# A change to a kernel

A Trainium2 kernel in raw Bass for eight cores. Each change is traced through the code before it is run; then its result is given, and at the end why.

## The inputs

From the reference program:

~~~python
kernel_name = 'mk_seq_postln_d2_jaxref_1024_3e9da8'
~~~

The reference program's inputs, by name, type and shape, before any split over the cores:

~~~text
L0_attn_x: float32 [8, 2048, 1024]
L0_attn_Wq: float32 [1024, 1024]
L0_attn_Wk: float32 [1024, 1024]
L0_attn_Wv: float32 [1024, 1024]
L0_attn_Wo: float32 [1024, 1024]
L0_attn_bo: float32 [1024]
L0_ffn_w_router: float32 [1024]
L0_ffn_W1: float32 [1024, 4096]
L0_ffn_b1: float32 [4096]
L0_ffn_W2: float32 [4096, 1024]
L0_ffn_b2: float32 [1024]
L1_attn_time_decay: float32 [1024]
L1_attn_time_first: float32 [1024]
L1_attn_time_mix_k: float32 [1024]
L1_attn_time_mix_v: float32 [1024]
L1_attn_time_mix_r: float32 [1024]
L1_attn_Wk: float32 [1024, 1024]
L1_attn_Wv: float32 [1024, 1024]
L1_attn_Wr: float32 [1024, 1024]
L1_attn_Wo: float32 [1024, 1024]
L1_ffn_w_r: float32 [1024, 1]
L1_ffn_b_r: float32 [1]
L1_ffn_W1: float32 [1024, 4096]
L1_ffn_b1: float32 [4096]
L1_ffn_W2: float32 [4096, 1024]
L1_ffn_b2: float32 [1024]
~~~

## The kernel

This version passes the check below. Parts that the changes do not touch are left out, as marked.

~~~python
import math
from contextlib import ExitStack
import numpy as np
import ml_dtypes
import concourse.bass as bass
import concourse.mybir as mybir
from concourse.bass_utils import run_bass_kernel_spmd
F32 = mybir.dt.float32
BF16 = mybir.dt.bfloat16
AF = mybir.ActivationFunctionType
ALU = mybir.AluOpType
AX = mybir.AxisListType
D = 1024
T = 2048
NC = 8
H = 16
HD = 64
FF = 4096
FC = FF // 128
NTT = 4
BF = ml_dtypes.bfloat16
EPS = 1e-5
NT = T // 128
NSEL = T // 2
NS = NSEL // 128
ROW = D + 8
def _slopes16():
    s = 2.0 ** (-0.5)
    return [s ** (i + 1) for i in range(16)]
SEMAPHORES = (
    "cp_in const_set id_in rt_in bo_in blank_in "
    "xb0_in xb1_in xb2_in xb3_in tri_in bsp_in ev_in "
    "wv0_in wv1_in wqk0_in wqk1_in e_set g_mm g_ev "
    "s_mm exp_done masked ctx_mm cx_out inv normed "
    "wo0_in wo1_in xr0_in xr1_in xr2_in xr3_in x_bias wr_in wr_sum "
    "rw_mm z_add z_sq st st_v act_ln r_exp score st_w a_exp x1_done x2_done "
    "x2a_out x2b_out row_mm row_ev cmp_done col_mm g_sum rank rk_done gate_e gate_d gate_r th_mm "
    "idb_set scat xs0_in xs1_in xs2_in xs_cast tp_mm tp_ev w1_0_in w1_1_in w1_2_in w1_3_in up_mm gelu "
    "w2_0_in w2_1_in w2_2_in w2_3_in w2_4_in w2_5_in w2_6_in w2_7_in b2_in dn_mm "
    "sl_b sl_p sl_z sl_sq sl_st sl_v sl_ln sl_r sl_c sl_out back0 back1 "
    "id2_in kvr0_in kvr1_in kvr2_in kvr3_in kvr4_in kvr5_in kvr6_in kvr7_in dec_a mix_set "
    "tt_mm mx_done lerp pr_mm ek er ekv chain den rcp_a rcp rwk "
).split()
class Sems(dict):
    def __getattr__(self, name):
        return self[name]
class Mem:
    pass
class Tally:
    def __init__(self, sem, n):
        self.sem, self.n = sem, n
    def inc(self, instruction):
        instruction.then_inc(self.sem, 1)
        self.n += 1
        return self.n
class Kern:
    def __init__(self):
        self.nc = bass.Bass("TRN2", target_bir_lowering=False)
        self.es = ExitStack()
        self.din = {}
        self.s = Sems()
        for name in SEMAPHORES:
            self.s[name] = self.es.enter_context(self.nc.semaphore("S_" + name))
        self.allocate()
    def dram_in(self, name, shape, dtype=F32):
        self.din[name] = self.nc.dram_tensor(name, shape, dtype, kind="ExternalInput").ap()
        return self.din[name]
    def sb(self, name, shape, dtype=F32, es=None):
        return (es or self.es).enter_context(self.nc.sbuf_tensor(name, shape, dtype))
    def allocate(self):
        nc, sb = self.nc, self.sb
        self.xT = self.dram_in("xT", [D, T]).rearrange("(c p) t -> c p t", p=128)
        self.cpack = self.dram_in("cpack", [128, 160])
        self.wqd = self.dram_in("Wqh", [NC, 128, 1024])
        self.wkd = self.dram_in("Wkh", [NC, 128, 1024])
        self.wvd = self.dram_in("Wvh", [2, 128, NC * 512])
        self.wod = self.dram_in("Woh", [2, 128, NC * 512])
        self.trid = self.dram_in("tri", [128, 128], BF16)
        self.bspd = self.dram_in("biasp", [128, 2 * STEEP * 16])
        self.evd = self.dram_in("keyscale", [128, 16 * H])
        self.w1d = [self.dram_in(f"W1g{i}", [NC, 128, 4 * 1024]) for i in range(2)]
        self.w2d = [self.dram_in(f"W2g{i}", [NC, 128, 4 * 1024]) for i in range(2)]
        self.ktd = self.dram_in("KTh", [128, NC * 1024])
        self.vtd = self.dram_in("VTh", [128, NC * 1024])
        self.rtd = self.dram_in("RTh", [128, NC * 1024])
        self.otd = self.dram_in("OTh", [128, NC * 1024])
        self.xrd = self.dram_in("xrows", [T, ROW])
        self.bod = self.dram_in("bo_row", [1, D])
        self.wrd = [self.dram_in(f"wr_row{n}", [1, D]) for n in range(2)]
        self.b2d = [self.dram_in(f"b2_row{n}", [1, D]) for n in range(2)]
        self.blankd = self.dram_in("blank", [1, ROW])
        self.idfd = self.dram_in("eye", [128, 128])
        self.rtd_ = self.dram_in("rank_tables", [128, 144])
        self.XS = [nc.dram_tensor(f"XS{n}", [NSEL, ROW], F32, kind="Internal").ap() for n in range(2)]
        self.X2 = nc.dram_tensor("X2", [T, D], F32, kind="Internal").ap()
        self.y = nc.dram_tensor("y", [T, D], F32, kind="ExternalOutput").ap()
        self.NEXT = [self.X2, self.y]
        self.CP = sb("CP", [128, 160])
        self.EPSC = sb("EPSC", [128, 2])
        self.ONE = sb("ONE", [128, 1], BF16)
        self.IDF = sb("IDF", [128, 128])
        self.SL = [self.es.enter_context(nc.psum_tensor(f"SL{i}", [128, 1024], F32))[:] for i in range(2)]
        self.P = [self.SL[i // 2][:, (i % 2) * 512:(i % 2) * 512 + 512] for i in range(4)]
        self.CX = self.es.enter_context(nc.psum_tensor("CX", [128, 1024], F32))[:]
        self.P += [self.CX[:, 0:512], self.CX[:, 512:1024]]
        with ExitStack() as a:
            self.TP = [a.enter_context(nc.psum_tensor(f"TP{i}", [128, 1024], BF16))[:] for i in range(2)]
        self.P += [self.es.enter_context(nc.psum_tensor(f"P{i}", [128, 512], F32))[:] for i in range(6, 8)]
        self.PAIR = [self.SL[0], self.SL[1], self.CX]
        with ExitStack() as a:
            sb("pad0", [128, 6 * ROW], F32, a)
            self.CXS = [sb(f"CXS{i}", [128, 1024], F32, a)[:] for i in range(2)]
            sb("pad1", [128, 16], F32, a)
            vtlo = sb("VTLO", [128, 4 * 16 * 256], BF16, a)
        with ExitStack() as a:
            self.ROWS = sb("ROWS", [128, NT * ROW], F32, a)[:].rearrange("p (t d) -> p t d", d=ROW)
        with ExitStack() as a:
            self.W2A = sb("W2A", [128, FC * D], BF16, a)[:]
        sb("REGION_A", [128, NT * ROW])
        with ExitStack() as a:
            self.W1A = [sb(f"W1A{i}", [128, 4096], BF16, a)[:] for i in range(4)]
        with ExitStack() as a:
            m = self.SLOT = Mem()
            m.XP = [sb(f"XP{i}", [128, D], F32, a)[:] for i in range(2)]
            m.OUT = [sb(f"OUTs{i}", [128, D], F32, a)[:] for i in range(2)]
            m.BG = sb("BG", [128, D], F32, a)[:]
            m.JS = sb("JS", [128, D], BF16, a)[:]
            m.ST = [sb(f"slst{i}", [128, 12], F32, a)[:] for i in range(2)]
            m.IDX = sb("IDX", [128, NS], mybir.dt.int32, a)[:]
        with ExitStack() as a:
            m = self.R = Mem()
            m.XK = sb("XK", [128, 3 * NC * 512], BF16, a)[:].rearrange("p (i c t) -> p i c t", i=3, c=NC)
            m.MX = [sb(f"MX{i}", [128, 512], F32, a)[:] for i in range(4)]
        self.XBA = sb("XB", [128, NC * T], BF16)
        self.XB = [self.XBA[:, c * T:(c + 1) * T] for c in range(NC)]
        with ExitStack() as a:
            vthi = sb("VTHI", [128, 4 * 16 * 256], BF16, a)
            self.VT = [vtlo, vthi]
            self.VT4 = [v[:].rearrange("p (h t a d) -> p h t a d", h=4, t=16, a=4) for v in self.VT]
            self.PB = [sb(f"PBt{i}", [128, 1024], BF16, a)[:] for i in range(4)]
            self.REC = sb("REC", [64, 1024], F32, a)
            self.TRI = sb("TRI", [128, 128], BF16, a)
            self.BSP = sb("BSP", [128, 2 * STEEP * 16], F32, a)
            self.EV = sb("EV", [128, 16 * H], F32, a)
            self.BO = sb("BO", [128, D], F32, a)[:]
            self.WQK = sb("WQK", [128, 4096], BF16, a)
            qk = [sb(f"QK{i}", [128, 2 * T], BF16, a) for i in range(2)]
            self.QT = [q[:, 0:T] for q in qk]
            self.KT = [q[:, T:2 * T] for q in qk]
            self.WO = [self.WQK[:], qk[0][:]]
            self.CTX = [sb(f"CTX{c}", [128, T], BF16, a) for c in range(4)]
            with ExitStack() as b:
                self.WV = [sb(f"WV{i}", [128, 4096], BF16, b)[:] for i in range(2)]
            self.CTX += [sb(f"CTX{c}", [128, T], BF16, a) for c in range(4, NC)]
        with ExitStack() as a:
            m = self.ROUTE = Mem()
            m.WR = sb("WR", [128, D], F32, a)[:]
            m.TWICE = [sb(f"TWICE{i}", [128, D], F32, a)[:] for i in range(2)]
            m.SROW = sb("SROWB", [128, T], F32, a)[:]
            m.CMP = [sb(f"CMP{i}", [128, T], BF16, a)[:] for i in range(2)]
            m.JW = sb("JW", [128, D], BF16, a)[:]
            m.JQ = sb("JQ", [128, D], BF16, a)[:]
            m.JE = sb("JE", [128, 128], BF16, a)[:]
            m.SUM = sb("stSUM", [128, NT], F32, a)[:]
            m.ZW = sb("stZW", [128, NT], F32, a)[:]
            m.SSQ = sb("stSSQ", [128, NT], F32, a)[:]
            m.M = sb("stM", [128, NT], F32, a)[:]
            m.Q = sb("stQ", [128, NT], F32, a)[:]
            m.V = sb("stV", [128, NT], F32, a)[:]
            m.R = sb("stR", [128, NT], F32, a)[:]
            m.B = sb("stB", [128, NT], F32, a)[:]
            m.T1 = sb("stT1", [128, NT], F32, a)[:]
            m.SC = sb("stSC", [128, NT], F32, a)[:]
            m.U = sb("stU", [128, NT], F32, a)[:]
            m.W = sb("stW", [128, NT], F32, a)[:]
            m.A2 = sb("stA2", [128, NT], F32, a)[:]
            m.CGE = sb("stCGE", [128, NT], F32, a)[:]
            m.EQ = sb("stEQ", [128, NT], F32, a)[:]
            m.GS = sb("stGS", [128, NT], F32, a)[:]
            m.E = sb("stE", [128, NT], F32, a)[:]
            m.E1 = sb("stE1", [128, NT], F32, a)[:]
# ... lines 182 to 194 left out
        with ExitStack() as a:
            m = self.R
            m.EE = [sb(f"EE{i}", [128, 1024], F32, a)[:].rearrange("p (i t) -> p i t", i=2) for i in range(3)]
            m.AB = [sb(f"AB{i}", [128, 2 * 513], F32, a)[:].rearrange("p (i t) -> p i t", i=2) for i in range(2)]
            m.ER = [sb(f"ER{i}", [128, 512], F32, a)[:] for i in range(2)]
            m.MX += [sb(f"MX{i}", [128, 512], F32, a)[:] for i in (4, 5)]
            m.CAB = sb("CAB", [128, 2 * NC], F32, a)[:].rearrange("p (c i) -> p c i", i=2)
            m.CAR = sb("CAR", [128, 2 * NC], F32, a)[:].rearrange("p (b c) -> p b c", b=2)
            m.OMK = sb("OMK", [128, 3 * NC], F32, a)[:]
            m.DEC = sb("DEC", [128, NC], F32, a)[:]
            m.DCOL = sb("DCOL", [128, NC], F32, a)[:]
            m.EU = sb("EU", [128, NC], F32, a)[:]
            m.KVR = [None] * NC
# ... lines 208 to 211 left out
            for c in (0, 1, 2, 3):
                m.KVR[c] = sb(f"KVR{c}", [128, 3 * 1024], BF16, a)[:]
            m.RWK = sb("RWK", [128, NC * T], BF16, a)[:]
STEPS = 40
QT_AT = (0, 4, 12, 24)
STEEP = 3
def step_no(hp, qt, kt):
    return hp * STEPS + QT_AT[qt] + kt
def group_qk(hp, tt, which):
    if hp == 0:
        return 10 * tt + which
    return 40 + (hp - 1) * 8 + 2 * tt + which
def group_v(tile, half):
    return 10 * (tile // 4) + 2 + 2 * (tile % 4) + half
GROUPS = 40 + 7 * 8
# ... lines 227 to 318 left out
def attn_scalar(e, k):
    s = k.s
    e.wait_ge(s.ev_in, 16)
    for tile in range(16):
        for half in range(2):
            e.activation(k.VT4[half][:, :, tile, 1:4:2, :],
                         k.EV[:, tile * 16 + half * 8:tile * 16 + half * 8 + 8].rearrange(
                             "p (h b) -> p h b", b=2).unsqueeze(3).to_broadcast([128, 4, 2, 64]),
                         AF.Identity).then_inc(s.e_set, 1)
    e.wait_ge(s.bsp_in, 16)
    e.wait_ge(s.const_set, 3)
    def invert(m):
        e.wait_ge(s.cx_out, m + 1)
        if m > 0:
            e.wait_ge(s.normed, 2 * m)
        e.activation(k.REC[:], k.CXS[m % 2][64:128, :], AF.Ln).then_inc(s.inv, 1)
        e.wait_ge(s.inv, 2 * m + 1)
        e.activation(k.REC[:], k.REC[:], AF.Exp, scale=-1.0).then_inc(s.inv, 1)
# ... lines 337 to 358 left out
def attn_vector(e, k):
    s, P = k.s, k.P
    e.wait_ge(s.ev_in, 16)
    def evict(g):
# ... lines 363 to 369 left out
        else:
            tile, half = 4 * (g // 10) + (r - 2) // 2, r % 2
            ev = k.EV[:, tile * 16 + half * 8:tile * 16 + half * 8 + 8]
            e.tensor_tensor(k.VT4[half][:, :, tile, 0:3:2, :],
                            P[6 + g % 2].rearrange("p (h b d) -> p h b d", b=2, d=64),
                            ev.rearrange("p (h b) -> p h b", b=2).unsqueeze(3).to_broadcast([128, 4, 2, 64]),
                            ALU.mult).then_inc(s.g_ev, 1)
    def take_out(m):
        hp, qt = m // NTT, m % NTT
        e.wait_ge(s.ctx_mm, step_no(hp, qt, 4 * qt + 3) + 1)
        if m >= 2:
            e.wait_ge(s.normed, 2 * (m - 1))
        e.tensor_copy(k.CXS[m % 2], k.CX).then_inc(s.cx_out, 1)
    def normalise(m):
        hp, q0 = m // NTT, (m % NTT) * 512
        e.wait_ge(s.cx_out, m + 1)
        e.wait_ge(s.inv, 2 * m + 2)
        for i in range(2):
            e.tensor_tensor(k.CTX[hp][64 * i:64 * i + 64, q0:q0 + 512], k.CXS[m % 2][0:64, i * 512:(i + 1) * 512],
                            k.REC[:, i * 512:(i + 1) * 512], ALU.mult).then_inc(s.normed, 1)
    e.wait_ge(s.tri_in, 16)
    tri = k.TRI[:].unsqueeze(1).to_broadcast([128, 2, 128])
    evicted = 0
    for g in range(10):
# ... lines 394 to 414 left out
def attn_gpsimd(e, k):
    s = k.s
    def load_x(tt):
        e.dma_start(out=k.XBA[:].rearrange("p (c t) -> p c t", t=T)[:, :, tt * 512:(tt + 1) * 512],
                    in_=k.xT.rearrange("c p t -> p c t")[:, :, tt * 512:(tt + 1) * 512]
                    ).then_inc(s[f"xb{tt}_in"], 16)
    def load_qk(hp):
        w0 = (hp % 2) * 2048
        sem = s.wqk0_in if hp % 2 == 0 else s.wqk1_in
        e.dma_start(out=k.WQK[:, w0:w0 + 1024], in_=k.wqd[hp]).then_inc(sem, 16)
        e.dma_start(out=k.WQK[:, w0 + 1024:w0 + 2048], in_=k.wkd[hp]).then_inc(sem, 16)
# ... lines 426 to 433 left out
    def add_bias(tiles):
        for t in tiles:
            e.tensor_tensor(k.ROWS[:, t, 0:D], k.ROWS[:, t, 0:D], k.BO, ALU.add).then_inc(s.x_bias, 1)
    for hp in range(2, H // 2):
        e.wait_ge(s.g_mm, 32 if hp == 2 else 40 + (hp - 2) * 8)
# ... lines 439 to 456 left out
def attn_sync(e, k):
    s = k.s
    rows = k.xrd.rearrange("(t p) d -> p t d", p=128)
    e.wait_ge(s.ctx_mm, STEPS)
    e.dma_start(out=k.XS[1], in_=k.blankd.to_broadcast([NSEL, ROW])).then_inc(s.blank_in, 16)
    e.dma_start(out=k.ROWS[:, 0:6, :], in_=rows[:, 0:6, :]).then_inc(s.xr0_in, 16)
    e.wait_ge(s.ctx_mm, 4 * STEPS)
    e.dma_start(out=k.ROWS[:, 8:12, :], in_=rows[:, 8:12, :]).then_inc(s.xr1_in, 16)
    e.dma_start(out=k.ROWS[:, 12:16, :], in_=rows[:, 12:16, :]).then_inc(s.xr2_in, 16)
    e.wait_ge(s.normed, 2 * (H // 2) * NTT)
    e.dma_start(out=k.ROWS[:, 6:8, :], in_=rows[:, 6:8, :]).then_inc(s.xr3_in, 16)
def biased_before(t):
    return t + 1 if t < 6 else t - 1 if t >= 8 else t + 9
def rows_tensor(e, k, n):
    s, m = k.s, k.ROUTE
    w = NT * n
    if n == 0:
        e.wait_ge(s.normed, 2 * (H // 2) * NTT - 2)
        e.wait_ge(s.cx_out, (H // 2) * NTT)
    else:
        e.wait_ge(s.ek, 4 * NC)
        e.wait_ge(s.ekv, 4 * NC)
        e.wait_ge(s.er, 4 * NC)
    e.wait_ge(s.wo0_in, 16 * (n + 1))
    e.wait_ge(s.wo1_in, 16 * (n + 1))
    e.wait_ge(s.id_in, 16)
    for it in range(NT + 4):
        t = it
        if t < NT:
            if n == 0 and t == 12:
                e.wait_ge(s.normed, 2 * (H // 2) * NTT)
            if n == 1 and t % 4 == 0:
                e.wait_ge(s.rwk, 8 * (t // 4 + 1))
            if t >= 3:
                e.wait_ge(s.z_add, w + t - 2)
            for c in range(NC):
                src = k.CTX[c][:, t * 128:t * 128 + 128] if n == 0 else k.R.RWK[:, c * T + t * 128:c * T + t * 128 + 128]
                for half in range(2):
                    out = k.WO[half] if n == 0 else k.R.OT[half]
                    mm = e.matmul(k.PAIR[t % 3][:, half * 512:half * 512 + 512], src,
                                  out[:, c * 512:c * 512 + 512], start=(c == 0), stop=(c == NC - 1))
            mm.then_inc(s.rw_mm, 1)
        t = it - 2
        if 0 <= t < NT:
            e.wait_ge(s.score, w + t + 1)
            if t >= 1:
                e.wait_ge(s.row_ev, w + t)
            e.transpose(k.P[6][:, 0:128], m.SC[:, t:t + 1].to_broadcast([128, 128]),
                        k.IDF[:]).then_inc(s.row_mm, 1)
        t = it - 4
        if 1 <= t < NT:
            e.wait_ge(s.cmp_done, w + t + 1)
            if t >= 2:
                e.wait_ge(s.g_sum, (NT - 1) * n + t - 1)
            for u in range(t):
                mm = e.matmul(k.P[7][:, u:u + 1], m.CMP[t % 2][:, 128 * u:128 * u + 128],
                              k.ONE[:], start=True, stop=True)
            mm.then_inc(s.col_mm, 1)
    if n == 1:
        e.wait_ge(s.rank, 6)
        e.wait_ge(s.row_ev, 2 * NT)
        e.transpose(k.P[6][:, 0:128], m.TC.to_broadcast([128, 128]), k.IDF[:]).then_inc(s.th_mm, 1)
def rows_scalar(e, k, n):
    s, m = k.s, k.ROUTE
    w = NT * n
    ln = Tally(s.act_ln, 2 * w)
    for it in range(NT + 3):
# ... lines 524 to 528 left out
        if 0 <= t < NT:
            e.wait_ge(s.st_w, w + t + 1)
            a2 = ln.inc(e.activation(m.A2[:, t:t + 1], m.W[:, t:t + 1], AF.Ln, bias=k.EPSC[:, 1:2]))
            e.activation(k.ROWS[:, t, 0:D], k.ROWS[:, t, 0:D], AF.Identity, scale=m.R[:, t:t + 1],
                         bias=m.B[:, t:t + 1]).then_inc(s.x1_done, 1)
# ... lines 534 to 542 left out
        if t < NT:
            e.wait_ge(s.st_v, w + t + 1)
            r = ln.inc(e.activation(m.R[:, t:t + 1], m.V[:, t:t + 1], AF.Ln, bias=k.EPSC[:, 0:1]))
            e.wait_ge(s.act_ln, r)
            e.activation(m.R[:, t:t + 1], m.R[:, t:t + 1], AF.Exp, scale=-0.5).then_inc(s.r_exp, 1)
# ... lines 548 to 555 left out
def rows_vector(e, k, n):
# ... lines 557 to 562 left out
    e.memset(m.GS, 0.0)
    e.tensor_reduce(m.SW, m.WR, axis=AX.X, op=ALU.add).then_inc(s.wr_sum, 1)
    e.wait_ge(s.wr_sum, n + 1)
    for it in range(NT + 5):
        t = it
        if t < NT:
            e.wait_ge(s.rw_mm, w + t + 1)
            if n == 0:
                e.wait_ge(s.x_bias, biased_before(t))
            e.scalar_tensor_tensor(k.ROWS[:, t, 0:D], k.PAIR[t % 3], 1.0, k.ROWS[:, t, 0:D], ALU.mult, ALU.add,
                                   accum_out=m.SUM[:, t:t + 1]).then_inc(s.z_add, 1)
        t = it - 1
        if 0 <= t < NT:
            e.wait_ge(s.r_exp, w + t + 1)
            b = st.inc(e.scalar_tensor_tensor(m.B[:, t:t + 1], m.M[:, t:t + 1], -1.0, m.R[:, t:t + 1],
                                              ALU.mult, ALU.mult))
            u = st.inc(e.tensor_tensor(m.U[:, t:t + 1], m.V[:, t:t + 1], m.R[:, t:t + 1], ALU.mult))
            e.wait_ge(s.st, b)
            if n == 0:
                t1 = st.inc(e.tensor_tensor(m.T1[:, t:t + 1], m.B[:, t:t + 1], m.SW, ALU.mult))
            else:
                t1 = st.inc(e.tensor_scalar(m.T1[:, t:t + 1], m.B[:, t:t + 1], m.SW, k.CP[:, 144:145],
                                            ALU.mult, ALU.add))
            e.wait_ge(s.st, u)
            e.tensor_tensor(m.W[:, t:t + 1], m.U[:, t:t + 1], m.R[:, t:t + 1], ALU.mult).then_inc(s.st_w, 1)
            e.wait_ge(s.st, t1)
            e.scalar_tensor_tensor(m.SC[:, t:t + 1], m.ZW[:, t:t + 1], m.R[:, t:t + 1], m.T1[:, t:t + 1],
                                   ALU.mult, ALU.add).then_inc(s.score, 1)
        t = it
        if t < NT:
            e.wait_ge(s.z_add, w + t + 1)
            mean = st.inc(e.tensor_scalar(m.M[:, t:t + 1], m.SUM[:, t:t + 1], 1.0 / D, None, ALU.mult))
            e.scalar_tensor_tensor(m.JW, k.ROWS[:, t, 0:D], 1.0, m.WR, ALU.mult, ALU.mult,
                                   accum_out=m.ZW[:, t:t + 1])
            e.wait_ge(s.st, mean)
            q = st.inc(e.tensor_tensor(m.Q[:, t:t + 1], m.M[:, t:t + 1], m.M[:, t:t + 1], ALU.mult))
            e.wait_ge(s.z_sq, w + t + 1)
            e.wait_ge(s.st, q)
# ... lines 601 to 603 left out
        if 0 <= t < NT:
# ... lines 605 to 607 left out
            e.tensor_scalar(m.CMP[t % 2][:, 0:128 * t + 128], m.SROW[:, 0:128 * t + 128], m.SC[:, t:t + 1], None,
                            ALU.is_ge, ALU.add, accum_out=m.CGE[:, t:t + 1])
            if t >= 1:
                e.wait_ge(s.cmp_done, w + t)
# ... lines 612 to 614 left out
        if 1 <= t < NT:
            e.wait_ge(s.col_mm, (NT - 1) * n + t)
            if t >= 2:
                e.wait_ge(s.g_sum, (NT - 1) * n + t - 1)
            e.tensor_tensor(m.GS[:, 0:t], m.GS[:, 0:t], k.P[7][:, 0:t], ALU.add).then_inc(s.g_sum, 1)
    if n == 0:
        e.wait_ge(s.gate_e, 1)
        e.tensor_scalar(m.E1, m.E, 1.0, None, ALU.add).then_inc(s.gate_d, 1)
    e.wait_ge(s.cmp_done, w + NT)
    c1 = rk.inc(e.tensor_tensor(m.CGE, m.CGE, m.EQ, ALU.subtract))
    if n == 0:
        e.wait_ge(s.gate_d, 1)
        e.wait_ge(s.x1_done, NT)
        e.reciprocal(k.ROWS[:, :, D], m.E1).then_inc(s.gate_r, 1)
    e.wait_ge(s.rank, c1)
    c2 = rk.inc(e.tensor_tensor(m.CGE, m.CGE, k.RTAB[:, 128:144], ALU.add))
    e.wait_ge(s.rank, c2)
    e.wait_ge(s.g_sum, (NT - 1) * (n + 1))
    if n == 0:
        e.tensor_tensor(m.RK, m.CGE, m.GS, ALU.subtract).then_inc(s.rk_done, 1)
    else:
        c3 = rk.inc(e.tensor_tensor(m.CGE, m.CGE, m.GS, ALU.subtract))
        e.wait_ge(s.rank, c3)
        rk.inc(e.scalar_tensor_tensor(m.E, m.CGE, NSEL - 1.0, m.SC, ALU.is_equal, ALU.mult, accum_out=m.TC))
        e.wait_ge(s.th_mm, 1)
        c5 = rk.inc(e.tensor_reduce(m.TH, k.P[6][:, 0:128], axis=AX.X, op=ALU.add))
        e.wait_ge(s.rank, c5)
        c6 = rk.inc(e.tensor_scalar(m.E1, m.SC, m.TH, None, ALU.is_gt))
        e.wait_ge(s.rank, c6)
        c7 = rk.inc(e.scalar_tensor_tensor(m.E1, m.E1, -2.0 * T, m.CGE, ALU.mult, ALU.add))
        e.wait_ge(s.rank, c7)
        e.tensor_scalar(m.RK, m.E1, 2.0 * T, None, ALU.add).then_inc(s.rk_done, 1)
def rows_sync(e, k, n):
    s, m = k.s, k.ROUTE
    if n == 0:
        e.wait_ge(s.cx_out, (H // 2) * NTT)
    else:
        e.wait_ge(s.rwk, 4 * NC)
    e.dma_start(out=k.RTAB[:], in_=k.rtd_).then_inc(s.rt_in, 16)
    e.dma_start(out=m.WR, in_=k.wrd[n].to_broadcast([128, D])).then_inc(s.wr_in, 16)
    out = k.NEXT[n].rearrange("(t p) d -> t p d", p=128)
    for t in range(NT):
        e.wait_ge(s.x2_done, NT * n + t + 1)
        e.dma_start(out=out[t], in_=m.TWICE[t % 2]).then_inc(s.x2a_out if t % 2 == 0 else s.x2b_out, 16)
def slots_gpsimd(e, k, n):
# ... lines 660 to 663 left out
    else:
        e.wait_ge(s.x1_done, 2 * NT)
        e.wait_ge(s.id2_in, 16)
        e.wait_ge(s.blank_in, 16)
    for t in range(NT):
# ... lines 669 to 673 left out
    def load_w2(g):
        e.dma_start(out=k.W2A[:, g * 4096:(g + 1) * 4096], in_=k.w2d[n][g]).then_inc(s[f"w2_{g}_in"], 16)
# ... lines 676 to 691 left out
def xs_load(k, n, j):
    at = 2 * NS * n + j
    return k.G.XS[at % 3], (k.s.xs0_in, k.s.xs1_in, k.s.xs2_in)[at % 3], 16 * (at // 3 + 1)
def slots_sync(e, k, n):
    s, m = k.s, k.G
    rows = k.XS[n].rearrange("(i p) d -> i p d", p=128)
    e.wait_ge(s.rw_mm, NT * (n + 1))
    e.dma_start(out=m.B2, in_=k.b2d[n].to_broadcast([128, D])).then_inc(s.b2_in, 16)
    e.wait_ge(s.scat, 16 * NT * (n + 1))
    for j in range(2 * NS):
        buf, sem, count = xs_load(k, n, j)
        if j >= NS + 3:
            e.wait_ge(s.sl_p, NS * n + j - NS - 2)
        elif j >= 3:
            e.wait_ge(s.xs_cast, NS * n + j - 2)
        e.dma_start(out=buf, in_=rows[j % NS]).then_inc(sem, 16)
def slots_tensor(e, k, n):
    s, m = k.s, k.G
    w = NS * n
    for i in range(NS):
        e.wait_ge(s.xs_cast, w + i + 1)
        if i == 0:
            e.wait_ge(s.idb_set, n + 1)
            e.wait_ge(s.row_ev, NT * (n + 1))
            e.wait_ge(s.rk_done, n + 1)
        if i >= 2:
            e.wait_ge(s.tp_ev, w + i - 1)
        for c in range(NC):
            mm = e.transpose(k.TP[i % 2][:, c * 128:(c + 1) * 128], m.XS16[i % 2][:, c * 128:(c + 1) * 128], k.IDB[:])
        mm.then_inc(s.tp_mm, 1)
    e.wait_ge(s.tp_ev, w + NS)
    e.wait_ge(s.z_add, NT * (n + 1))
    for f in range(FC):
        g, q = f // 4, f % 4
        if q == 0:
            e.wait_ge(s[f"w1_{g % 4}_in"], 16 * (2 * n + g // 4 + 1))
        if f >= 3:
            e.wait_ge(s.gelu, FC * n + f - 2)
        for c in range(NC):
            for half in range(2):
                mm = e.matmul(k.PAIR[f % 3][:, half * 512:half * 512 + 512],
                              k.W1A[g % 4][:, q * 1024 + c * 128:q * 1024 + c * 128 + 128],
                              m.XST[:, c * NSEL + half * 512:c * NSEL + half * 512 + 512],
                              start=(c == 0), stop=(c == NC - 1))
        mm.then_inc(s.up_mm, 1)
    e.wait_ge(s.gelu, FC * (n + 1))
    for i in range(NS):
        if i >= 3:
            e.wait_ge(s.sl_z, w + i - 2)
        for f in range(FC):
            if i == 0 and f % 4 == 0:
                e.wait_ge(s[f"w2_{f // 4}_in"], 16 * (n + 1))
            for half in range(2):
                mm = e.matmul(k.PAIR[i % 3][:, half * 512:half * 512 + 512],
                              m.H[:, f * NSEL + i * 128:f * NSEL + i * 128 + 128],
                              k.W2A[:, f * D + half * 512:f * D + half * 512 + 512],
                              start=(f == 0), stop=(f == FC - 1))
        mm.then_inc(s.dn_mm, 1)
def slots_vector(e, k, n):
    s, g, m = k.s, k.G, k.SLOT
    w = NS * n
    xst = g.XST.rearrange("p (c t) -> p c t", c=NC)
    def transposed(i):
        e.wait_ge(s.tp_mm, w + i + 1)
        e.tensor_copy(xst[:, :, 128 * i:128 * i + 128],
                      k.TP[i % 2].rearrange("p (c t) -> p c t", c=NC)).then_inc(s.tp_ev, 1)
    e.wait_ge(s.rw_mm, NT * (n + 1))
    e.tensor_copy(k.IDB[:], k.IDF[:]).then_inc(s.idb_set, 1)
    for j in range(NS):
        buf, sem, count = xs_load(k, n, j)
        e.wait_ge(sem, count)
        if j >= 2:
            e.wait_ge(s.tp_mm, w + j - 1)
        e.tensor_copy(g.XS16[j % 2], buf[:, 0:D]).then_inc(s.xs_cast, 1)
        if j >= 1:
            transposed(j - 1)
    transposed(NS - 1)
    e.wait_ge(s.up_mm, FC * (n + 1))
    def prepare(i):
        x, sem, count = xs_load(k, n, NS + i)
        e.wait_ge(sem, count)
        if i >= 2:
            e.wait_ge(s.sl_out, w + i - 1)
        if i == 0:
            e.wait_ge(s.b2_in, 16 * (n + 1))
        e.tensor_copy(m.IDX[:, i:i + 1], x[:, D + 1:D + 2])
        if n == 0:
            b = 2 * i
            e.tensor_copy(m.ST[i % 2][:, 0:1], x[:, D:D + 1]).then_inc(s.sl_b, 1)
            e.wait_ge(s.sl_b, b + 1)
            if i >= 1:
                e.wait_ge(s.sl_p, i)
            e.tensor_scalar(m.BG, g.B2, m.ST[i % 2][:, 0:1], None, ALU.mult).then_inc(s.sl_b, 1)
            e.wait_ge(s.sl_b, b + 2)
            e.scalar_tensor_tensor(m.XP[i % 2], x[:, 0:D], 2.0, m.BG, ALU.mult, ALU.add).then_inc(s.sl_p, 1)
        else:
            e.scalar_tensor_tensor(m.XP[i % 2], x[:, 0:D], 1.0, g.B2, ALU.mult, ALU.add).then_inc(s.sl_p, 1)
    prepare(0)
    for i in range(NS):
        if i + 1 < NS:
            prepare(i + 1)
        st, xp = m.ST[i % 2], m.XP[i % 2]
        e.wait_ge(s.dn_mm, w + i + 1)
        e.wait_ge(s.sl_p, w + i + 1)
        e.scalar_tensor_tensor(xp, k.PAIR[i % 3], st[:, 0:1] if n == 0 else 1.0, xp, ALU.mult, ALU.add,
                               accum_out=st[:, 1:2]).then_inc(s.sl_z, 1)
        e.wait_ge(s.sl_z, w + i + 1)
        e.tensor_scalar(st[:, 2:3], st[:, 1:2], 1.0 / D, None, ALU.mult).then_inc(s.sl_st, 1)
        e.wait_ge(s.sl_st, 2 * (w + i) + 1)
        e.tensor_tensor(st[:, 3:4], st[:, 2:3], st[:, 2:3], ALU.mult).then_inc(s.sl_st, 1)
        e.wait_ge(s.sl_st, 2 * (w + i) + 2)
        e.wait_ge(s.sl_sq, w + i + 1)
        e.scalar_tensor_tensor(st[:, 5:6], st[:, 4:5], 1.0 / D, st[:, 3:4], ALU.mult, ALU.subtract).then_inc(s.sl_v, 1)
        e.wait_ge(s.sl_r, w + i + 1)
        e.scalar_tensor_tensor(st[:, 8:9], st[:, 2:3], -1.0, st[:, 7:8], ALU.mult, ALU.mult).then_inc(s.sl_c, 1)
def slots_scalar(e, k, n):
    s, g, m = k.s, k.G, k.SLOT
    w = NS * n
    act, b1 = (AF.Gelu_apprx_tanh, 8) if n == 0 else (AF.Gelu, 96)
    e.wait_ge(s.x2a_out, 16 * 8 * (n + 1))
    e.wait_ge(s.x2b_out, 16 * 8 * (n + 1))
    e.wait_ge(s.scat, 16 * NT * (n + 1))
    for f in range(FC):
        e.wait_ge(s.up_mm, FC * n + f + 1)
        e.activation(g.H[:, f * NSEL:(f + 1) * NSEL], k.PAIR[f % 3], act,
                     bias=k.CP[:, b1 + f:b1 + f + 1], scale=1.0).then_inc(s.gelu, 1)
    for i in range(NS):
        st, xp = m.ST[i % 2], m.XP[i % 2]
        e.wait_ge(s.sl_z, w + i + 1)
        e.activation(m.JS, xp, AF.Square, accum_out=st[:, 4:5]).then_inc(s.sl_sq, 1)
        e.wait_ge(s.sl_v, w + i + 1)
        e.activation(st[:, 6:7], st[:, 5:6], AF.Ln, bias=k.EPSC[:, 0:1]).then_inc(s.sl_ln, 1)
        e.wait_ge(s.sl_ln, w + i + 1)
        e.activation(st[:, 7:8], st[:, 6:7], AF.Exp, scale=-0.5).then_inc(s.sl_r, 1)
        e.wait_ge(s.sl_c, w + i + 1)
        if i >= 2 or n == 1:
            e.wait_ge(s.back0 if i % 2 == 0 else s.back1, 16 * (4 * n + i // 2))
        e.activation(m.OUT[i % 2], xp, AF.Identity, scale=st[:, 7:8], bias=st[:, 8:9]).then_inc(s.sl_out, 1)
NU = NTT * NC
def mix_sync(e, k):
    s = k.s
    e.wait_ge(s.back0, 16 * NS // 2)
    e.wait_ge(s.back1, 16 * NS // 2)
    rows = k.X2.rearrange("(t p) d -> t p d", p=128)
    for t in range(NT):
        e.dma_start(out=k.ROWS[:, t, 0:D], in_=rows[t]).then_inc(s[f"xr{t // 4}_in"], 16)
    e.dma_start(out=k.ROWS[:, :, D:ROW], in_=k.xrd.rearrange("(t p) d -> p t d", p=128)[:, :, D:ROW]
                ).then_inc(s.id2_in, 16)
def mix_gpsimd(e, k):
    s, m = k.s, k.R
    e.wait_ge(s.dn_mm, NS)
    for c in range(NC):
        for i, w in enumerate((k.ktd, k.vtd, k.rtd)):
            e.dma_start(out=m.KVR[c][:, i * 1024:(i + 1) * 1024],
                        in_=w[:, c * 1024:(c + 1) * 1024]).then_inc(s[f"kvr{c}_in"], 16)
    ot = k.otd.rearrange("p (c g m) -> p c g m", g=2, m=512)
    e.wait_ge(s.pr_mm, 3 * (NU - 6))
    e.dma_start(out=m.OT[0].rearrange("p (c m) -> p c m", m=512), in_=ot[:, :, 0]).then_inc(s.wo0_in, 16)
    e.wait_ge(s.pr_mm, 3 * (NU - 4))
    e.dma_start(out=m.OT[1].rearrange("p (c m) -> p c m", m=512), in_=ot[:, :, 1]).then_inc(s.wo1_in, 16)
    e.wait_ge(s.pr_mm, 3 * NU)
    for g in range(4):
        e.dma_start(out=k.W1A[g], in_=k.w1d[1][g]).then_inc(s[f"w1_{g}_in"], 16)
def mix_tensor(e, k):
    s, m, P = k.s, k.R, k.P
    e.wait_ge(s.sl_z, NS)
    free = (s.ek, s.ekv, s.er)
    for blk in range(NTT):
        e.wait_ge(s[f"xr{blk}_in"], 16 + 64)
        for c in range(NC):
            i = blk * NC + c
            if i >= 2:
                e.wait_ge(s.lerp, 3 * (i - 1))
            for j in range(4):
                mm = e.transpose(P[4 + i % 2][:, 128 * j:128 * j + 128],
                                 k.ROWS[:, 4 * blk + j, c * 128:(c + 1) * 128], k.IDF[:])
            mm.then_inc(s.tt_mm, 1)
        for c in range(NC):
            u = blk * NC + c
            if blk == 0:
                e.wait_ge(s[f"kvr{c}_in"], 48)
            for i in range(3):
                if u >= 2:
                    e.wait_ge(free[i], u - 1)
                for kc in range(NC):
                    if c == 0:
                        e.wait_ge(s.lerp, 3 * (blk * NC + kc) + i + 1)
                    mm = e.matmul(P[(0, 2, 6)[i] + u % 2], m.KVR[c][:, i * 1024 + kc * 128:i * 1024 + kc * 128 + 128],
                                  m.XK[:, i, kc, :], start=(kc == 0), stop=(kc == NC - 1))
                mm.then_inc(s.pr_mm, 1)
def mix_scalar(e, k):
    s, m, P = k.s, k.R, k.P
    e.wait_ge(s.dn_mm, NS)
    e.activation(m.DEC, k.CP[:, 56:64], AF.Exp).then_inc(s.dec_a, 1)
    e.activation(m.EU, k.CP[:, 64:72], AF.Exp).then_inc(s.dec_a, 1)
    e.wait_ge(s.dec_a, 1)
    e.activation(m.DCOL, m.DEC, AF.Exp, scale=-1.0).then_inc(s.dec_a, 1)
    def scaled(blk):
        for c in range(NC):
            j = blk * NC + c
            e.wait_ge(s.tt_mm, j + 1)
            for i in range(3):
                q = 3 * j + i
                if q >= 6:
                    e.wait_ge(s.lerp, q - 5)
                e.activation(m.MX[q % 6], P[4 + j % 2], AF.Identity,
                             scale=k.CP[:, 72 + 8 * i + c:73 + 8 * i + c]).then_inc(s.mx_done, 1)
    def inverse(u):
        x = m.EE[u % 3][:, 1, :]
        e.wait_ge(s.den, u + 1)
        e.activation(x, x, AF.Ln).then_inc(s.rcp_a, 1)
        e.wait_ge(s.rcp_a, u + 1)
        e.activation(x, x, AF.Exp, scale=-1.0).then_inc(s.rcp, 1)
    for u in range(NU):
        if u % NC == 0:
            scaled(u // NC)
        e.wait_ge(s.pr_mm, 3 * u + 1)
        if u >= 3:
            e.wait_ge(s.rwk, u - 2)
        e.activation(m.EE[u % 3][:, 1, :], P[u % 2], AF.Exp).then_inc(s.ek, 1)
        e.wait_ge(s.pr_mm, 3 * u + 3)
        if u >= 2:
            e.wait_ge(s.den, u - 1)
        e.activation(m.ER[u % 2], P[6 + u % 2], AF.Exp, scale=-1.0).then_inc(s.er, 1)
        if u >= 1:
            inverse(u - 1)
    inverse(NU - 1)
def mix_vector(e, k):
    s, m, P = k.s, k.R, k.P
    ch = Tally(s.chain, 0)
    e.wait_ge(s.dn_mm, NS)
    e.memset(m.CAB, 0.0).then_inc(s.mix_set, 1)
    e.memset(m.CAR, 0.0).then_inc(s.mix_set, 1)
    e.tensor_scalar(m.OMK, k.CP[:, 72:96], -1.0, 1.0, ALU.mult, ALU.add).then_inc(s.mix_set, 1)
    e.wait_ge(s.mix_set, 3)
    e.wait_ge(s.dec_a, 3)
    def lerps(blk):
        e.wait_ge(s.pr_mm, 3 * NC * blk)
        for c in range(NC):
            j = blk * NC + c
            x = P[4 + j % 2]
            car, kept = m.CAR[:, blk % 2, c:c + 1], m.CAR[:, 1 - blk % 2, c:c + 1]
            if blk > 0:
                e.wait_ge(s.lerp, 3 * (j - NC) + 3)
            e.wait_ge(s.mx_done, 3 * (j + 1))
            for i in range(3):
                q = 3 * j + i
                om = m.OMK[:, 8 * i + c:8 * i + c + 1]
                e.scalar_tensor_tensor(m.XK[:, i, c, 0:1], car, om, m.MX[q % 6][:, 0:1], ALU.mult, ALU.add)
                if i == 2:
                    e.tensor_copy(kept, x[:, 511:512])
                e.scalar_tensor_tensor(m.XK[:, i, c, 1:512], x[:, 0:511], om, m.MX[q % 6][:, 1:512],
                                       ALU.mult, ALU.add).then_inc(s.lerp, 1)
    def product(u):
        e.wait_ge(s.pr_mm, 3 * u + 2)
        e.wait_ge(s.ek, u + 1)
        ee = m.EE[u % 3]
        e.tensor_tensor(ee[:, 0, :], ee[:, 1, :], P[2 + u % 2], ALU.mult).then_inc(s.ekv, 1)
    def chain(u):
        c = u % NC
        ee, ab = m.EE[u % 3], m.AB[u % 2]
        decay = m.DCOL[:, c:c + 1].to_broadcast([128, 512])
        c0 = ch.inc(e.tensor_copy(ab[:, :, 0], m.CAB[:, c, :]))
        e.tensor_tensor_scan(ab[:, 1, 1:513], decay, ee[:, 1, :], m.CAB[:, c, 1:2], ALU.mult, ALU.add)
        e.wait_ge(s.ekv, u + 1)
        c1 = ch.inc(e.tensor_tensor_scan(ab[:, 0, 1:513], decay, ee[:, 0, :], m.CAB[:, c, 0:1], ALU.mult, ALU.add))
        e.wait_ge(s.chain, c1)
        e.tensor_copy(m.CAB[:, c, :], ab[:, :, 512])
        c2 = ch.inc(e.scalar_tensor_tensor(ee, ee, m.EU[:, c:c + 1], ab[:, :, 0:512], ALU.mult, ALU.add))
        e.wait_ge(s.er, u + 1)
        e.wait_ge(s.chain, c2)
        e.scalar_tensor_tensor(ee[:, 1, :], m.ER[u % 2], 1.0, ee[:, 1, :], ALU.add, ALU.mult).then_inc(s.den, 1)
    def gated(u):
        blk, c = u // NC, u % NC
        e.wait_ge(s.rcp, u + 1)
        ee = m.EE[u % 3]
        at = c * T + blk * 512
        e.tensor_tensor(m.RWK[:, at:at + 512], ee[:, 0, :], ee[:, 1, :], ALU.mult).then_inc(s.rwk, 1)
    for u in range(NU):
        if u % NC == 0:
            lerps(u // NC)
            if u > 0:
                chain(u - 1)
        product(u)
        if u >= 2:
            gated(u - 2)
        if u % NC > 0:
            chain(u - 1)
    chain(NU - 1)
    gated(NU - 2)
    gated(NU - 1)
def tensor_program(e, k):
    attn_tensor(e, k)
    rows_tensor(e, k, 0)
    slots_tensor(e, k, 0)
    mix_tensor(e, k)
    rows_tensor(e, k, 1)
    slots_tensor(e, k, 1)
def scalar_program(e, k):
    attn_scalar(e, k)
    rows_scalar(e, k, 0)
    slots_scalar(e, k, 0)
    mix_scalar(e, k)
    rows_scalar(e, k, 1)
    slots_scalar(e, k, 1)
def vector_program(e, k):
    s = k.s
    e.memset(k.EPSC[:, 0:1], EPS).then_inc(s.const_set, 1)
    e.memset(k.EPSC[:, 1:2], EPS / 4).then_inc(s.const_set, 1)
    e.memset(k.ONE[:], 1.0).then_inc(s.const_set, 1)
    e.wait_ge(s.id_in, 16)
    e.wait_ge(s.cp_in, 16)
    attn_vector(e, k)
    rows_vector(e, k, 0)
    slots_vector(e, k, 0)
    mix_vector(e, k)
    rows_vector(e, k, 1)
    slots_vector(e, k, 1)
def gpsimd_program(e, k):
    attn_gpsimd(e, k)
    slots_gpsimd(e, k, 0)
    mix_gpsimd(e, k)
    slots_gpsimd(e, k, 1)
def sync_program(e, k):
    s = k.s
    e.dma_start(out=k.EV[:], in_=k.evd).then_inc(s.ev_in, 16)
    e.dma_start(out=k.BSP[:], in_=k.bspd).then_inc(s.bsp_in, 16)
    e.dma_start(out=k.TRI[:], in_=k.trid).then_inc(s.tri_in, 16)
    e.dma_start(out=k.IDF[:], in_=k.idfd).then_inc(s.id_in, 16)
    e.dma_start(out=k.BO, in_=k.bod.to_broadcast([128, D])).then_inc(s.bo_in, 16)
    e.dma_start(out=k.CP[:], in_=k.cpack).then_inc(s.cp_in, 16)
    attn_sync(e, k)
    rows_sync(e, k, 0)
    slots_sync(e, k, 0)
    mix_sync(e, k)
    rows_sync(e, k, 1)
    slots_sync(e, k, 1)
    e.wait_ge(s.x2a_out, 16 * NT)
    e.wait_ge(s.x2b_out, 16 * NT)
    e.wait_ge(s.back0, 16 * NS)
    e.wait_ge(s.back1, 16 * NS)
def build():
    k = Kern()
    with k.nc.Block() as block:
        @block.tensor
        def _(e):
            tensor_program(e, k)
        @block.scalar
        def _(e):
            scalar_program(e, k)
        @block.vector
        def _(e):
            vector_program(e, k)
        @block.gpsimd
        def _(e):
            gpsimd_program(e, k)
        @block.sync
        def _(e):
            sync_program(e, k)
    k.es.close()
    return k.nc, sorted(k.din)
def _tile_wcol(W, ncol):
    K, M = W.shape
    return np.ascontiguousarray(
        W.reshape(K // 128, 128, M // ncol, ncol).transpose(2, 1, 0, 3))
def _tile_wrow(W):
    K, M = W.shape
    return np.ascontiguousarray(W.reshape(K // 128, 128, M).transpose(1, 0, 2))
def host_prep(inputs):
    slopes = _slopes16()
    d = {}
    d["Wqh"] = _tile_wcol(np.asarray(inputs["L0_attn_Wq"]), 128).reshape(NC, 128, 1024)
    d["Wkh"] = _tile_wcol(np.asarray(inputs["L0_attn_Wk"]), 128).reshape(NC, 128, 1024)
    Wv = np.asarray(inputs["L0_attn_Wv"])
    d["Wvh"] = np.ascontiguousarray(
        Wv.reshape(NC, 128, 2, 512).transpose(2, 1, 0, 3)).reshape(2, 128, NC * 512)
    Wo = np.asarray(inputs["L0_attn_Wo"])
    d["Woh"] = np.ascontiguousarray(
        Wo.reshape(NC, 128, 2, 512).transpose(2, 1, 0, 3)).reshape(2, 128, NC * 512)
    cp = np.zeros((128, 160), np.float32)
    def packcol(vec, c0):
        v = np.asarray(vec).reshape(-1, 128).T
        cp[:, c0:c0 + v.shape[1]] = v
        return c0 + v.shape[1]
    packcol(inputs["L0_attn_bo"], 0)
    packcol(inputs["L0_ffn_b1"], 8)
    packcol(inputs["L0_ffn_b2"], 40)
    packcol(inputs["L0_ffn_w_router"], 48)
    packcol(inputs["L1_attn_time_decay"], 56)
    packcol(inputs["L1_attn_time_first"], 64)
    packcol(inputs["L1_attn_time_mix_k"], 72)
    packcol(inputs["L1_attn_time_mix_v"], 80)
    packcol(inputs["L1_attn_time_mix_r"], 88)
    packcol(inputs["L1_ffn_b1"], 96)
    packcol(inputs["L1_ffn_b2"], 128)
    packcol(inputs["L1_ffn_w_r"].reshape(-1), 136)
    cp[:, 144] = float(np.asarray(inputs["L1_ffn_b_r"]).reshape(-1)[0])
    d["cpack"] = cp
    def grp4(W):
        K, M = W.shape
        return np.ascontiguousarray(
            W.reshape(K // 128, 128, M // 512, 4, 128)
             .transpose(2, 1, 3, 0, 4)
             .reshape(M // 512, 128, 4 * K))
    def grp4row(W):
        K, M = W.shape
        return np.ascontiguousarray(
            W.reshape(K // 512, 4, 128, M)
             .transpose(0, 2, 1, 3)
             .reshape(K // 512, 128, 4 * M))
    d["W1g0"] = grp4(np.asarray(inputs["L0_ffn_W1"]))
    d["W2g0"] = grp4row(np.asarray(inputs["L0_ffn_W2"]))
    def colblocks(Wt):
        return np.ascontiguousarray(
            _tile_wcol(Wt, 128).reshape(NC, 128, 1024)
            .transpose(1, 0, 2)).reshape(128, NC * 1024)
    d["KTh"] = colblocks(np.asarray(inputs["L1_attn_Wk"]).T)
    d["VTh"] = colblocks(np.asarray(inputs["L1_attn_Wv"]).T)
    d["RTh"] = colblocks(np.asarray(inputs["L1_attn_Wr"]).T)
    d["OTh"] = _tile_wrow(np.asarray(inputs["L1_attn_Wo"]).T).reshape(128, NC * 1024)
    d["W1g1"] = grp4(np.asarray(inputs["L1_ffn_W1"]))
    d["W2g1"] = grp4row(np.asarray(inputs["L1_ffn_W2"]))
    p = np.arange(128, dtype=np.float64)
    biasp = np.zeros((128, 2 * STEEP, 16), np.float64)
    keyscale = np.ones((128, 16, H), np.float64)
    for h in range(H):
        if h < 2 * STEEP:
            for dv in range(-12, 4):
                biasp[:, h, dv + 12] = slopes[h] * (128.0 * dv + p - 256.0) / 8.0
        else:
            for kt in range(16):
# ... lines 1123 to 1140 left out
_PROG = []
def kernel(**inputs):
    x = np.asarray(inputs["L0_attn_x"])
    B = x.shape[0]
# ... lines 1145 to 1161 left out
~~~

## The check

Each version is built for the chip and then run in the instruction-level simulator with its race detector on. The run must end, and the outputs must be finite and agree with the reference within bounds. A version can fail by a data race, a semaphore race, a deadlock, NaN or inf, wrong values, a read of memory that it has not written, or a refusal by the build. The simulator fills memory that was never written with NaN and refuses most reads of bytes that still belong to an earlier tile.

## Change 1, to the kernel above

~~~diff
--- before.py
+++ after.py
@@ -38,7 +38,7 @@
     "idb_set scat xs0_in xs1_in xs2_in xs_cast tp_mm tp_ev w1_0_in w1_1_in w1_2_in w1_3_in up_mm gelu "
     "w2_0_in w2_1_in w2_2_in w2_3_in w2_4_in w2_5_in w2_6_in w2_7_in b2_in dn_mm "
     "sl_b sl_p sl_z sl_sq sl_st sl_v sl_ln sl_r sl_c sl_out back0 back1 "
-    "id2_in kvr0_in kvr1_in kvr2_in kvr3_in kvr4_in kvr5_in kvr6_in kvr7_in dec_a mix_set "
+    "id2_in kvr0_in kvr1_in kvr2_in kvr3_in kvr4_in kvr5_in kvr6_in kvr7_in dec_a mix_set ab_set ab_sum cab "
     "tt_mm mx_done lerp pr_mm ek er ekv chain den rcp_a rcp rwk "
 ).split()
 class Sems(dict):
@@ -839,17 +839,32 @@
                 ).then_inc(s.id2_in, 16)
 def mix_gpsimd(e, k):
     s, m = k.s, k.R
+    def sums(u0, u1):
+        for u in range(u0, u1):
+            c = u % NC
+            e.wait_ge(s.ek, u + 1)
+            if u >= NC:
+                e.wait_ge(s.cab, u - NC + 1)
+            if u >= 2:
+                e.wait_ge(s.den, u - 1)
+            e.tensor_copy(m.AB[u % 2][:, 1, 0:1], m.CAB[:, c, 1:2]).then_inc(s.ab_set, 1)
+            e.tensor_tensor_scan(m.AB[u % 2][:, 1, 1:513], m.DCOL[:, c:c + 1].to_broadcast([128, 512]),
+                                 m.EE[u % 3][:, 1, :], m.CAB[:, c, 1:2], ALU.mult, ALU.add
+                                 ).then_inc(s.ab_sum, 1)
     e.wait_ge(s.dn_mm, NS)
     for c in range(NC):
         for i, w in enumerate((k.ktd, k.vtd, k.rtd)):
             e.dma_start(out=m.KVR[c][:, i * 1024:(i + 1) * 1024],
                         in_=w[:, c * 1024:(c + 1) * 1024]).then_inc(s[f"kvr{c}_in"], 16)
     ot = k.otd.rearrange("p (c g m) -> p c g m", g=2, m=512)
+    e.wait_ge(s.mix_set, 3)
+    sums(0, NU - 5)
     e.wait_ge(s.pr_mm, 3 * (NU - 6))
     e.dma_start(out=m.OT[0].rearrange("p (c m) -> p c m", m=512), in_=ot[:, :, 0]).then_inc(s.wo0_in, 16)
+    sums(NU - 5, NU - 3)
     e.wait_ge(s.pr_mm, 3 * (NU - 4))
     e.dma_start(out=m.OT[1].rearrange("p (c m) -> p c m", m=512), in_=ot[:, :, 1]).then_inc(s.wo1_in, 16)
-    e.wait_ge(s.pr_mm, 3 * NU)
+    sums(NU - 3, NU)
     for g in range(4):
         e.dma_start(out=k.W1A[g], in_=k.w1d[1][g]).then_inc(s[f"w1_{g}_in"], 16)
 def mix_tensor(e, k):
@@ -951,12 +966,13 @@
         c = u % NC
         ee, ab = m.EE[u % 3], m.AB[u % 2]
         decay = m.DCOL[:, c:c + 1].to_broadcast([128, 512])
-        c0 = ch.inc(e.tensor_copy(ab[:, :, 0], m.CAB[:, c, :]))
-        e.tensor_tensor_scan(ab[:, 1, 1:513], decay, ee[:, 1, :], m.CAB[:, c, 1:2], ALU.mult, ALU.add)
+        c0 = ch.inc(e.tensor_copy(ab[:, 0, 0:1], m.CAB[:, c, 0:1]))
         e.wait_ge(s.ekv, u + 1)
         c1 = ch.inc(e.tensor_tensor_scan(ab[:, 0, 1:513], decay, ee[:, 0, :], m.CAB[:, c, 0:1], ALU.mult, ALU.add))
         e.wait_ge(s.chain, c1)
-        e.tensor_copy(m.CAB[:, c, :], ab[:, :, 512])
+        e.wait_ge(s.ab_set, u + 1)
+        e.wait_ge(s.ab_sum, u + 1)
+        e.tensor_copy(m.CAB[:, c, :], ab[:, :, 512]).then_inc(s.cab, 1)
         c2 = ch.inc(e.scalar_tensor_tensor(ee, ee, m.EU[:, c:c + 1], ab[:, :, 0:512], ALU.mult, ALU.add))
         e.wait_ge(s.er, u + 1)
         e.wait_ge(s.chain, c2)
~~~

### Trace

1. The diff, hunk by hunk.
 - `SEMAPHORES`: adds `ab_set`, `ab_sum`, `cab`.
 - `mix_gpsimd`: a new `sums(u0, u1)` copies `CAB[:, c, 1:2]` to column 0 of `AB[u % 2]` plane 1 and runs the plane-1 scan from `EE[u % 3][:, 1, :]` and `DCOL` on GpSimd.
 - `mix_gpsimd`, calls: a wait on `mix_set`, then `sums` over 0..26, 27..28 and 29..31 around the two `OT` loads. `e.wait_ge(s.pr_mm, 3 * NU)` before the four `W1A` loads is replaced by the last call.
 - `chain` in `mix_vector`: the plane-1 scan goes, the column-0 copy shrinks to plane 0, two waits are added, and the `CAB` copy increments `cab`.

2. First trips of `sums`. NU = 4 * 8 = 32.
 - u = 0 waits ek >= 1 and writes AB[0] plane 1. CAB is zeroed by a memset that increments `mix_set`; the wait for 3 covers it.
 - Is DCOL written before GpSimd reads it? GpSimd has no `dec_a` wait. ScalarE writes DCOL, then later issues the activation that increments `ek`. The Trainium skill's PSUM page gives ScalarE a strict FIFO queue and says engine-attached updates fire on completion, so ek >= 1 comes behind DCOL. This closes.

3. Reuse of AB. At u = 2, GpSimd writes AB[0] again and waits `den` >= 1. The `den` of u = 0 comes from the vector instruction behind `e.wait_ge(s.chain, c2)`, and c2 is the reader of `ab[:, :, 0:512]`. The `CAB` copy, which reads column 512, stands before c2 on the same queue. At u = 31 the wait is den >= 30, the chain of u = 29, which used AB[1]. The slot is free each time.

4. Carry in CAB. At u = 8 (c = 0) GpSimd waits cab >= 1, the copy of chain 0; at u = 31, cab >= 24, the copy of chain 23, which is also c = 7. In the other direction, chain u overwrites CAB only after `ab_set` >= u + 1 and `ab_sum` >= u + 1, so both GpSimd reads are done. The GpSimd copy writes column 0 and the scan writes 1:513, so neither needs the other's result.

5. EE plane 1. The GpSimd scan reads it while c2 on VectorE overwrites `ee` in place. The `ab_sum` wait stands before c2, so the read is over. ScalarE refills EE[u % 3] for u + 3 after rwk >= u + 1, which follows `gated(u)` and so c2. `product` writes plane 0 only. Nothing is open here.

6. Vector side. c2 reads ab plane 0 column 0, written by c0. c1 is a later count on the same `chain` tally and is waited for, so c0 is covered. Plane 1 is covered by `ab_set` and `ab_sum`. Each new semaphore has one incrementing engine and rises by one.

7. Can the new waits form a cycle? Chain u needs GpSimd u; GpSimd u needs ek u + 1, chain u - 2 and chain u - 8. ek u + 1 needs rwk u - 2, which is `gated(u - 3)`, issued in vector trip u - 1. Vector trip u runs `product(u)` before `chain(u - 1)`, or chain(u - 1) first when u % 8 == 0, and ek u needs neither. Before u = 27 GpSimd waits pr_mm >= 78, and before u = 29 pr_mm >= 84; TensorE reaches these from ek, ekv and er of earlier units, all of which precede chains 27 and 29. No cycle appears.

8. Legality. CAB, DCOL, EE and AB are SBUF tensors, so GpSimd touches no PSUM. The Trainium skill does not say whether the scan may be issued on GpSimd; no printed line refuses it.

9. The removed wait. `W1A` is allocated in an ExitStack at the same address as `m.XK` and the first MX tiles.
 - Each W1A tile is 4096 bf16, 8192 bytes per partition. XK is 3 * 8 * 512 bf16, 24576 bytes, so plane i of XK is 8 * 512 * 2 = 8192 bytes.
 - W1A[0] therefore lies on XK plane 0, W1A[1] on plane 1, W1A[2] on plane 2, and W1A[3] on MX0..MX3.
 - `mix_tensor` reads `m.XK[:, i, kc, :]` as the moving operand. For u = 31 the groups i = 0, 1, 2 raise pr_mm to 94, 95 and 96. The old wait, 3 * 32 = 96, covered all three.

10. Does the last `sums` call replace it? For u = 31 it waits ek >= 32, cab >= 24 and den >= 30.
 - ek 32 comes from an activation behind `e.wait_ge(s.pr_mm, 3 * u + 1)`, which is 94. That proves only the i = 0 group has finished.
 - den 30 belongs to u = 29, whose chain stands behind `product(30)` and its wait for 3 * 30 + 2, so pr_mm up to 92.
 - cab 24 is older still. The earlier explicit pr_mm waits are 78 and 84.
 So GpSimd's latest knowledge is pr_mm >= 94; 95 and 96 have no path to it.

11. Could the GpSimd scan of u = 31 supply the order? It reads EE, DCOL and CAB and writes AB, and nothing in it depends on groups i = 1 or i = 2. The vector chain of 31 does need them through ekv 32 and er 32, yet GpSimd never waits for that chain: no cab 32 or den 32 wait precedes the loads. Nor does TensorE wait for W1A here; those groups wait only for ekv >= 30 and er >= 30.

12. Consequence. The DMA writes of W1A[1] and W1A[2] are unordered against the u = 31 matmul reads of XK planes 1 and 2, 8 matmuls each. W1A[0] is safe through pr_mm 94. MX0..MX3 are safe: their last reads are the lerps of block 3, which precede block 3's projections.

13. The left-out lines of `allocate` hold G and OT, among others; neither they nor those of `slots_gpsimd` alter step 9's printed addresses or the pr_mm waits before these loads.

14. Weighing. The carries, the AB slots and the cross-engine scan are ordered. The lost pr_mm 96 wait leaves DMA writes and matmul reads of the same SBUF bytes with no order on any schedule, so a race detector should report it. A build refusal of the GpSimd scan is a lesser possibility. The forecast is a data race on XK under W1A[1] and W1A[2].

Verdict before the run: it fails with a data race (chance of passing: 5 in 100).

### Result

The version was refused by the build.

~~~text
ValueError: I-12945: Engine Pool is invalid for TensorScalarPtr instruction. Must be DVE. A tensor_tensor_scan runs only on the Vector engine (DVE), and the compiler refuses the program. Use nc.vector.tensor_tensor_scan
  line 1063, in _: gpsimd_program(e, k)
  line 1029, in gpsimd_program: mix_gpsimd(e, k)
  line 861, in mix_gpsimd: sums(0, NU - 5)
  line 851, in sums: e.tensor_tensor_scan(m.AB[u % 2][:, 1, 1:513], m.DCOL[:, c:c + 1].to_broadcast([128, 512]),
~~~

## Why change 1 failed

Another version passed the same check. Against the failing version (the hunks that bear on the fault; one other is left out):

~~~diff
--- before.py
+++ after.py
@@ -839,32 +839,27 @@
                 ).then_inc(s.id2_in, 16)
 def mix_gpsimd(e, k):
     s, m = k.s, k.R
-    def sums(u0, u1):
-        for u in range(u0, u1):
-            c = u % NC
-            e.wait_ge(s.ek, u + 1)
-            if u >= NC:
-                e.wait_ge(s.cab, u - NC + 1)
-            if u >= 2:
-                e.wait_ge(s.den, u - 1)
-            e.tensor_copy(m.AB[u % 2][:, 1, 0:1], m.CAB[:, c, 1:2]).then_inc(s.ab_set, 1)
-            e.tensor_tensor_scan(m.AB[u % 2][:, 1, 1:513], m.DCOL[:, c:c + 1].to_broadcast([128, 512]),
-                                 m.EE[u % 3][:, 1, :], m.CAB[:, c, 1:2], ALU.mult, ALU.add
-                                 ).then_inc(s.ab_sum, 1)
     e.wait_ge(s.dn_mm, NS)
     for c in range(NC):
         for i, w in enumerate((k.ktd, k.vtd, k.rtd)):
             e.dma_start(out=m.KVR[c][:, i * 1024:(i + 1) * 1024],
                         in_=w[:, c * 1024:(c + 1) * 1024]).then_inc(s[f"kvr{c}_in"], 16)
     ot = k.otd.rearrange("p (c g m) -> p c g m", g=2, m=512)
-    e.wait_ge(s.mix_set, 3)
-    sums(0, NU - 5)
+    def gated(u0, u1):
+        for u in range(u0, u1):
+            blk, c = u // NC, u % NC
+            e.wait_ge(s.rcp, u + 1)
+            ee = m.EE[u % 3]
+            at = c * T + blk * 512
+            e.tensor_tensor(m.RWK[:, at:at + 512], ee[:, 0, :], ee[:, 1, :], ALU.mult).then_inc(s.rwk, 1)
+    gated(0, NU - 8)
     e.wait_ge(s.pr_mm, 3 * (NU - 6))
     e.dma_start(out=m.OT[0].rearrange("p (c m) -> p c m", m=512), in_=ot[:, :, 0]).then_inc(s.wo0_in, 16)
-    sums(NU - 5, NU - 3)
+    gated(NU - 8, NU - 6)
     e.wait_ge(s.pr_mm, 3 * (NU - 4))
     e.dma_start(out=m.OT[1].rearrange("p (c m) -> p c m", m=512), in_=ot[:, :, 1]).then_inc(s.wo1_in, 16)
-    sums(NU - 3, NU)
+    gated(NU - 6, NU)
+    e.wait_ge(s.pr_mm, 3 * NU)
     for g in range(4):
         e.dma_start(out=k.W1A[g], in_=k.w1d[1][g]).then_inc(s[f"w1_{g}_in"], 16)
 def mix_tensor(e, k):
@@ -961,41 +956,32 @@
         e.wait_ge(s.pr_mm, 3 * u + 2)
         e.wait_ge(s.ek, u + 1)
         ee = m.EE[u % 3]
+        if u >= 3:
+            e.wait_ge(s.rwk, u - 2)
         e.tensor_tensor(ee[:, 0, :], ee[:, 1, :], P[2 + u % 2], ALU.mult).then_inc(s.ekv, 1)
     def chain(u):
         c = u % NC
         ee, ab = m.EE[u % 3], m.AB[u % 2]
         decay = m.DCOL[:, c:c + 1].to_broadcast([128, 512])
-        c0 = ch.inc(e.tensor_copy(ab[:, 0, 0:1], m.CAB[:, c, 0:1]))
+        c0 = ch.inc(e.tensor_copy(ab[:, :, 0], m.CAB[:, c, :]))
+        e.tensor_tensor_scan(ab[:, 1, 1:513], decay, ee[:, 1, :], m.CAB[:, c, 1:2], ALU.mult, ALU.add)
         e.wait_ge(s.ekv, u + 1)
         c1 = ch.inc(e.tensor_tensor_scan(ab[:, 0, 1:513], decay, ee[:, 0, :], m.CAB[:, c, 0:1], ALU.mult, ALU.add))
         e.wait_ge(s.chain, c1)
-        e.wait_ge(s.ab_set, u + 1)
-        e.wait_ge(s.ab_sum, u + 1)
-        e.tensor_copy(m.CAB[:, c, :], ab[:, :, 512]).then_inc(s.cab, 1)
+        e.tensor_copy(m.CAB[:, c, :], ab[:, :, 512])
         c2 = ch.inc(e.scalar_tensor_tensor(ee, ee, m.EU[:, c:c + 1], ab[:, :, 0:512], ALU.mult, ALU.add))
         e.wait_ge(s.er, u + 1)
         e.wait_ge(s.chain, c2)
         e.scalar_tensor_tensor(ee[:, 1, :], m.ER[u % 2], 1.0, ee[:, 1, :], ALU.add, ALU.mult).then_inc(s.den, 1)
-    def gated(u):
-        blk, c = u // NC, u % NC
-        e.wait_ge(s.rcp, u + 1)
-        ee = m.EE[u % 3]
-        at = c * T + blk * 512
-        e.tensor_tensor(m.RWK[:, at:at + 512], ee[:, 0, :], ee[:, 1, :], ALU.mult).then_inc(s.rwk, 1)
     for u in range(NU):
         if u % NC == 0:
             lerps(u // NC)
             if u > 0:
                 chain(u - 1)
         product(u)
-        if u >= 2:
-            gated(u - 2)
         if u % NC > 0:
             chain(u - 1)
     chain(NU - 1)
-    gated(NU - 2)
-    gated(NU - 1)
 def tensor_program(e, k):
     attn_tensor(e, k)
     rows_tensor(e, k, 0)
~~~

The message names the cause: `tensor_tensor_scan` was issued on the Pool engine. `gpsimd_program` calls `mix_gpsimd`, whose first call of `sums` is `sums(0, NU - 5)`. There, at u = 0, the builder meets `e.tensor_tensor_scan(m.AB[u % 2][:, 1, 1:513], ...)` with `e` being GpSimd and refuses it: "Must be DVE". The rule, that this scan runs only on the Vector engine, comes from the message. The GpSimd page does not state it. The Vector engine page names `tensor_tensor_scan` among its own instructions, which points the same way without ruling Pool out.

The same instruction stands in the passing kernel's `chain`, where `e` is the Vector engine; that placement is what protected it.

In the repair, the first hunk shown deletes `sums` with its scan, and the second puts `e.tensor_tensor_scan(ab[:, 1, 1:513], decay, ee[:, 1, :], ...)` back on the Vector engine. This cures the refusal, since the operation is again on the engine the message demands. The repair instead moves `gated` to GpSimd, an ordinary `tensor_tensor` multiply on SBUF operands, which the build accepted. It also restores `e.wait_ge(s.pr_mm, 3 * NU)` before the `W1A` loads; that concerns a second fault, a race, which the check never reached because the build stopped first.

On a chip. The build refuses this version, so no program exists and nothing reaches a chip.

The trace in hindsight. Step 8 went wrong. It asked whether the scan may be issued on GpSimd, noted that no printed line refuses it, and left the answer open; step 14 then ranked refusal as "a lesser possibility". Operand memory was checked, but engine support for the opcode was not. Every scan in the printed lines of the passing kernel is in `chain` of `mix_vector`, and the Vector engine page lists the scan with that engine's instructions. The GpSimd page's common operations do not include it. Those facts made refusal a leading suspect, though the flat rule is printed only in the message. A build refusal also precedes any race, so step 14 ranked them in the wrong order.

Steps 9 to 12 stand up in the code: `W1A[1]` and `W1A[2]` overlie XK planes 1 and 2, and `ek` 32 proves only `pr_mm` 94. That race is likely real but not run. The passing version does not have it, because the wait for 96 is back.

To carry over. When a change moves an instruction from the Vector engine to GpSimd, check that the opcode itself runs on GpSimd, as well as that its operands lie in SBUF; `tensor_tensor_scan` is Vector-only. Rank a doubtful opcode ahead of any race, since the build is met first.
